# A change to a kernel

A Trainium2 kernel in raw Bass. Each change is traced through the code before it is run; then its result is given, and at the end why.

## The inputs

The reference program's inputs, by name, type and shape:

~~~text
L0_attn_x: float32 [8, 512, 128]
L0_attn_W_qkv: float32 [128, 384]
L0_ffn_gate_weight: float32 [32, 128]
L0_ffn_e_score_correction_bias: float32 [32]
L0_ffn_experts_gate_up: float32 [32, 128, 128]
L0_ffn_experts_down: float32 [32, 128, 64]
L0_ffn_shared_gate_w: float32 [128, 128]
L0_ffn_shared_up_w: float32 [128, 128]
L0_ffn_shared_down_w: float32 [128, 128]
L1_attn_q_w: float32 [128, 128]
L1_attn_q_b: float32 [128]
L1_attn_k_w: float32 [128, 128]
L1_attn_k_b: float32 [128]
L1_attn_v_w: float32 [128, 128]
L1_attn_v_b: float32 [128]
L1_attn_o_w: float32 [128, 128]
L1_attn_o_b: float32 [128]
L1_attn_qn_scale: float32 [128]
L1_attn_kn_scale: float32 [128]
L1_ffn_w_gate: int32 [384, 128]
L1_ffn_w_up: int32 [384, 128]
L1_ffn_w_down: int32 [128, 384]
~~~

## The kernel

This version passes the check below. Parts that the changes do not touch are left out, as marked.

~~~python
import math
from contextlib import ExitStack
import concourse.bass as bass
from concourse import mybir
F32 = mybir.dt.float32
F32R = mybir.dt.float32r
BF16 = mybir.dt.bfloat16
U32 = mybir.dt.uint32
I32 = mybir.dt.int32
ALU = mybir.AluOpType
ACT = mybir.ActivationFunctionType
AX = mybir.AxisListType
P = 128
NB = 8
T = 512
NT = T // P
H = 16
HD = P // H
HG = 4
NG = H // HG
CT = P // HG
PER_O = 2
NO = NG // PER_O
SLOT = CT // PER_O
PARTS = 3
# ... lines 26 to 28 left out
HALF = P // 2
PAIR_DIMS = HD // 2
UN = 2
NU = NG * NT * (HG // UN)
PSLOTS = 4
NE = NG * NT
E = 32
EI = 64
NPAIR = E // 2
FF = NPAIR + 1
TOPG, TOPK, NGRP = 4, 6, 8
ROUTE_SCALE = 2.5
# ... lines 41 to 45 left out
WEIGHT_SCALE = 1.0 / 127.0
S1_N = H * NT
FB = 3
LATE = 8
WARM = (5, 2, 3)
# ... lines 51 to 57 stand in the diff
LOOP_U = 11
LOOP_U1 = 14
V1_AT, RMS_AT, SCALE_AT = 10, 14, 19
FRONT_AT = (16, 21, 24, 28)
FIRST_AT, V_FIRST_AT = (2, 4, 6, 9), 13
FFN_W_AT = range(18, 30)
# ... lines 64 to 70 stand in the diff
def exists(turn, b):
    if not isinstance(b, int):
        return True
# ... lines 74 to 81 stand in the diff
def turn_before(turn, b):
    order = TURNS[:TURNS.index(turn)]
    for back in range(2):
        for t in reversed(order):
            if BANK[t] == BANK[turn] and exists(t, b - back):
                return t, back
# ... lines 88 to 94 left out
def is_first(b):
    return isinstance(b, int) and b == 0
def is_last(b):
    return isinstance(b, int) and b == NB - 1
def layernorm_buffers(ctx, nc, name):
    def sb(n, shape):
        return ctx.enter_context(nc.sbuf_tensor(f"{name}_{n}", shape, F32))
    def sem(n):
        return ctx.enter_context(nc.semaphore(f"{name}_{n}"))
# ... lines 104 to 113 left out
def layernorm_apply(nc, dve, g, ln, b, y):
    X = g["X"]
    dve.wait_ge(ln["pool"], 2 * b + 2)
    for k in range(NT):
        ins = nc.vector.tensor_scalar(X[:, b, k, :], y[:, k, :], ln["mv"][:, k, 0:1], ln["rstd"][:, k:k + 1],
                                      ALU.subtract, ALU.mult)
    ins.then_inc(ln["x_done"], 1)
def layernorm_apply_pool(nc, pool, g, ln, b, y, gate=None):
# ... lines 122 to 127 left out
        nc.gpsimd.tensor_tensor(gate[:, :], g["zero"][:, :], g["zero"][:, :], ALU.add)
    nc.gpsimd.tensor_tensor(g["X"][:, b, :, :], y[:, :, :], ln["rstd"][:, :].unsqueeze(2).broadcast_to(spread),
                            ALU.mult).then_inc(ln["x_done"], 1)
def layernorm_pool(nc, pool, g, ln, b):
    pool.wait_ge(ln["dve"], 2 * NT * (b + 1))
    nc.gpsimd.tensor_tensor(ln["ve"][:, :], ln["mv"][:, :, 1], g["eps"][:, :], ALU.add).then_inc(ln["pool"], 1)
    pool.wait_ge(ln["pool"], 2 * b + 1)
    nc.gpsimd.tensor_tensor(ln["rstd"][:, :], ln["ve"][:, :], g["neg_half"][:, :], ALU.pow).then_inc(ln["pool"], 1)
def v_tiles(flat):
    return flat[:, SLOT:].rearrange("p (k h c) -> p k h c", k=NT, h=H)
# ... lines 138 to 142 left out
def outputs_of(att, n):
    size = PER_O * HG * HD
    return att[:, :, n * size:(n + 1) * size].rearrange("p k (q j c) -> p k j q c", q=PER_O, j=HG)
def divide_outputs(nc, att, n, o, rec, done):
    to, spread = outputs_of(att, n), [P, NT, HG, HD]
    for q in range(PER_O):
        ins = nc.vector.tensor_tensor(to[:, :, :, q, :], o[:, :, :, q, 0:HD],
                                      rec[:, :, :, q].unsqueeze(3).broadcast_to(spread), ALU.mult)
    ins.then_inc(done, 1)
def scale_turned(nc, dve, turned, rec, rows, n, ready, value, rec_done, done):
    parts = turned[:, :].rearrange("p (k q c) -> p k q c", q=PER_O, c=SLOT)
    dve.wait_ge(ready, value)
    nc.vector.tensor_scalar_add(rec[:, :, :], parts[:, :, :, HD], RENORM_EPS).then_inc(rec_done, 1)
# ... lines 156 to 166 left out
def write_first_pairs(sp, scratch, parts, n, done):
    dst = scratch.rearrange("r p t -> p r t")
    for k in range(2):
        src = parts[:, n, 0:2, :] if n == 0 else parts[:, n, 1 + k:2 + k, :].broadcast_to([P, 2, T])
        sp.dma_start(dst[:, 2 * k:2 * k + 2, :], src).then_inc(done, 16)
def write_last_pairs(sp, scratch, parts, n, done):
    dst = scratch.rearrange("r p t -> p r t")
    sp.dma_start(dst[:, 4:6, :], parts[:, n, 0:3:2, :]).then_inc(done, 16)
def write_pairs(sp, scratch, parts, n, done):
    write_first_pairs(sp, scratch, parts, n, done)
    write_last_pairs(sp, scratch, parts, n, done)
def read_pairs(sp, scratch, dst, grp, done, halves=range(2)):
# ... lines 179 to 192 stand in the diff
    eng.wait_ge(split, 3 * k + 3)
    ops.tensor_tensor(parts[:, last, :], rest, parts[:, 1, :], ALU.subtract).then_inc(parts_done, 1)
def walk(eng, units, loop_u=LOOP_U, lead=True):
# ... lines 196 to 198 left out
    with eng.Fori(0, (NB - 2) // 2) as i:
# ... lines 200 to 205 left out
def attention0(outer, nc, g, x_t, w_qkv, select, load_more, more_in, e, m, wide):
    X, ident = g["X"], g["ident"]
    scratch = [[nc.dram_tensor(f"parts_{n}{i}", [PAIRS, P, T], BF16).ap() for i in range(2)] for n in "qk"]
    with ExitStack() as ctx:
        def sb(name, shape, dt=F32):
            return ctx.enter_context(nc.sbuf_tensor("a0_" + name, shape, dt))
        def sem(name):
            return outer.enter_context(nc.semaphore("a0_" + name))
        def at_top(name, shape, at):
            return nc.alloc_sbuf_tensor_at("a0_" + name, shape, F32 if at >= 2 * HH * T * 2 else BF16, offset=wide + at)
        w = sb("w", [P, 3, P])
        xt = [sb(f"xt{i}", [P, T]) for i in range(2)]
        size = HH * T * 2
        qs = [at_top("qs0", [P, HH, T], 0), sb("qs1", [P, HH, T], BF16)]
# ... lines 220 to 226 stand in the diff
        sel = prob[:, PSLOTS - 1, :, :].rearrange("p i t -> p (i t)").bitcast(BF16)[:, 0:2 * PARTS * PLACED * (HALF + QKR)]
        sel = sel.rearrange("p (n a j m) -> p n a j m", n=2, a=PARTS, j=PLACED)
        pool_gate = sb("pool_gate", [P, 1])
        nmax = sb("nmax", [P, 2, 2, HH * NT // 2])
        mrest = sb("mrest", [P, 2, HH * NT // 2])
        msplit = sb("msplit", [P, 2, PARTS, HH * NT // 2], BF16)
        mparts = sb("mparts", [HH * NT * PARTS, P], BF16)
        identb = sb("identb", [P, P], BF16)
        rec, att, ln = e["rec"], e["y"], e["ln0"]
# ... lines 236 to 245 stand in the diff
        first_out = [sem(f"first_out{n}") for n in "qk"]
        first_done, first_high, first_rest, first_mid, first_low = (
            sem("first_" + n) for n in ("done", "high", "rest", "mid", "low"))
        select_in, placed = sem("select_in"), [sem(f"placed{j}") for j in range(PLACED)]
        s1_done, max_done = sem("s1_done"), sem("max_done")
        mt_done, mt_chain, mt_parts, mt_copied = (sem(f"mt_{n}") for n in ("done", "chain", "parts", "copied"))
        s2_done, exp_done, pv_done = sem("s2_done"), sem("exp_done"), sem("pv_done")
        o_taken, ot_done, rec_done, att_done, sum_done = (
            sem(n) for n in ("o_taken", "ot_done", "rec_done", "att_done", "sum_done"))
        S2_C, EXP_C, PV_C, O_C, OT_C, ATT_C = NU, 2, PSLOTS // 2, 1, 2, 1
        PARTS_C, OUT_C, MAX_C, MP_C = 2, 6 * 16, 2 * 16, 2
# ... lines 257 to 262 stand in the diff
            return ps_f[0:HH * NT * PARTS, BANK[f"max{half_no}"], :].bitcast(BF16)[:, 0:P]
# ... lines 264 to 271 stand in the diff
                    write_pairs(sp, scratch[n][p], parts, n, parts_out)
            def first_stacks():
                for n in range(2):
                    sp.wait_ge(first_mid, 2 * n + 2)
                    write_first_pairs(sp, scratch[n][0], parts, n, first_out[n])
                    sp.wait_ge(first_low, 2 * n + 2)
                    write_last_pairs(sp, scratch[n][0], parts, n, first_out[n])
# ... lines 279 to 282 left out
            def ones_rows(i):
                for half in range(2):
                    src = bass.AP(tensor=g["fill"].tensor, offset=0, ap=[[0, PARTS], [1, HH * T]])
                    sp.dma_start(ks[i][HALF * half + QKR:HALF * half + MXR, :, :], src).then_inc(fill_in, 16)
# ... lines 287 to 291 left out
            def max_rows(b, p, half_no):
                sp.wait_ge(mt_copied, 2 * b + half_no + 1)
                for i in range(2):
# ... lines 295 to 303 stand in the diff
                    stack(b + 1, 1 - p, NG - 1, True)
                if qk_on:
                    parts_to_dram(b + 2, p)
                if fore:
                    max_rows(b + 1, 1 - p, 0)
                if qk_on:
# ... lines 310 to 324 stand in the diff
            sp.wait_ge(parts_out, 2 * OUT_C + OUT_C)
            for grp in range(NG - 1):
# ... lines 327 to 335 left out
        @block.scalar
        def _(act):
# ... lines 338 to 349 stand in the diff
            def take_max(b, half_no):
                k = 2 * b + half_no
                act.wait_ge(max_in, MAX_C * k + MAX_C)
                take(mparts[:, :], turned_max(half_no), mt_done, k + 1, mt_copied)
            def units(b, p, u0, u1, qk_on, fore, back, tail):
                for u in range(u0, u1):
                    if back:
                        act.wait_ge(s2_done, NU * b + u + 1 + S2_C)
                        if u % 2 == 0:
                            act.wait_ge(pv_done, NE * b + u // 2 - PSLOTS // 2 + 1 + PV_C)
                        nc.scalar.activation(prob[:, u % PSLOTS, :, :], ps_s[:, u % 2, :, :], ACT.Exp,
                                             scale=float(P) ** -0.5).then_inc(exp_done, 1)
                    for second in range(2):
# ... lines 363 to 384 stand in the diff
                    nc.scalar.activation(parts[:, n, 2 * n, in_half(i)], ps_s[:, n, i, 0:T // 2],
                                         ACT.Copy).then_inc(first_high, 1)
                for i in range(2):
                    act.wait_ge(first_rest, 2 * n + i + 1)
                    nc.scalar.activation(parts[:, n, 1, in_half(i)], rest[:, n, in_half(i)],
                                         ACT.Copy).then_inc(first_mid, 1)
            for k, (n, j) in enumerate(((0, 0), (0, 1), (1, 1))):
                act.wait_ge(first_done, 4 + (1, 3, 4)[k])
# ... lines 393 to 398 stand in the diff
        @block.tensor
        def _(pe):
            pe.sem_inc(s2_done, S2_C)
            pe.sem_inc(pv_done, PV_C)
            pe.sem_inc(ot_done, OT_C)
            def warm_up(count):
                columns = identb[:, :].unsqueeze(1).broadcast_to([P, NT, P])
# ... lines 406 to 408 left out
            warm_up(WARM[0])
            pe.wait_ge(w_in, 16)
# ... lines 411 to 426 stand in the diff
                    pe.wait_ge(placed[h // 2], 2)
                if n % (S1_N // NG) == 0:
                    pe.wait_ge(stack_in[h // HG], 64 * (b + 1))
                nc.tensor.matmul(ps_f[:, bank, :], stack_rows(qs[p], h, QKR)[:, qt * P:(qt + 1) * P],
                                 stack_rows(ks[p], h, QKR), start=True, stop=True).then_inc(s1_done, 1)
            def free_bank(b, t):
                before = turn_before(t, b)
                if before is None:
                    return
# ... lines 436 to 445 stand in the diff
                    pe.wait_ge(att_done, NO * (b - 1) + (int(t[1]) + 1) % NO + ATT_C)
            def take_turn(b, p, t, qk_on, fore, back, tail):
                if isinstance(t, int):
                    if back if t < LATE else fore:
# ... lines 450 to 463 stand in the diff
                        turn_max(b, 0)
                elif t == "max1":
                    if back:
                        free_bank(b, t)
                        turn_max(b - 1, 1)
                elif t == "o1":
                    if tail:
                        free_bank(b, t)
                        turn_o(b - 2, NO - 1)
                elif back:
# ... lines 474 to 477 left out
                    else:
                        free_bank(b, t)
                    turn_o(b - 1, int(t[1]))
            def s2(b, p, u):
# ... lines 482 to 487 stand in the diff
                for i in range(UN):
                    h = grp * HG + pair * UN + i
                    mm = nc.tensor.matmul(ps_s[:, u % 2, i, :], stack_rows(ks[p], h, MXR)[:, kt * P:(kt + 1) * P],
                                          stack_rows(qs[p], h, MXR), start=True, stop=True)
                mm.then_inc(s2_done, 1)
            def pv(b, p, e):
                grp, kt = e // NT, e % NT
                if e == 0:
                    pe.wait_ge(v_taken, b + 1)
# ... lines 497 to 510 left out
            def units(b, p, u0, u1, qk_on, fore, back, tail):
                for u in range(u0, u1):
                    if back:
                        s2(b, p, u)
                    for second in range(2):
                        if second and u % 2 and (back if u > 1 else tail):
                            if u > 1:
                                pv(b, p, u // 2 - 1)
                            else:
# ... lines 520 to 526 stand in the diff
                            pe.wait_ge(max_done, S1_N * NB)
                            pe.wait_ge(mt_copied, 2 * NB)
                            pe.wait_ge(att_done, NO * b + ATT_C)
                        if u == X_AT0[NB - 2]:
                            pe.wait_ge(ln["x_done"], NB)
                        front.tensor(pe, u)
            pe.wait_ge(xt_in[0], 16)
            for n in range(2):
# ... lines 535 to 542 stand in the diff
            pe.wait_ge(first_rest, 4)
            for j in range(PLACED):
                for n in range(2):
# ... lines 546 to 548 left out
                    for k, a in enumerate((2 * n, 1, 2 - 2 * n)):
                        mm = nc.tensor.matmul(ps_s[0:HALF + QKR, n, j, :], sel[:, n, a, j, :], parts[:, n, a, :],
# ... lines 551 to 557 left out
        def _(dve):
            dve.sem_inc(max_in, MAX_C)
            dve.sem_inc(ln["x_done"], 1)
            dve.sem_inc(att_done, ATT_C)
            dve.wait_ge(g["consts_in"], 16)
            nc.vector.tensor_copy(identb[:, :], ident[:, :]).then_inc(cleared, 1)
            for i in range(2):
                nc.vector.memset(v_tiles(va[i])[:, :, :, HD + 1:CT], 0.0)
                nc.vector.memset(va[i][:, 0:SLOT], 0.0).then_inc(cleared, 1)
                nc.vector.memset(v_tiles(va[i])[:, :, :, HD:HD + 1], 1.0).then_inc(cleared, 1)
# ... lines 568 to 575 left out
            def divide(b, n):
# ... lines 577 to 581 left out
                nc.vector.reciprocal(rec[:, :, :, :], o[:, :, :, :, HD]).then_inc(rec_done, 1)
# ... lines 583 to 587 left out
            def units(b, p, u0, u1, qk_on, fore, back, tail):
                for u in range(u0, u1):
                    for second in range(2):
                        for t in turns_of(u, second):
# ... lines 592 to 597 left out
                            if isinstance(t, int) and (back if t < LATE else fore):
                                reduce_max(*score_of(t, b), BANK[t])
                    if is_last(b):
                        front.vector(dve, u)
            for n in range(2):
                for i in range(2):
                    dve.wait_ge(first_high, 2 * n + i + 1)
                    nc.vector.tensor_tensor(rest[:, n, in_half(i)], ps_s[:, n, i, 0:T // 2],
                                            parts[:, n, 2 * n, in_half(i)], ALU.subtract).then_inc(first_rest, 1)
                for i in range(2):
# ... lines 608 to 615 stand in the diff
        @block.gpsimd
        def _(pool):
            pool.sem_inc(parts_done, 2 + PARTS_C)
            pool.sem_inc(parts_out, 2 * OUT_C)
            pool.sem_inc(split, 6)
            pool.sem_inc(mt_parts, MP_C)
            def split_max(b, half_no):
                k = 2 * b + half_no
                src = nmax[:, half_no, :, :]
                zero = g["zero"][:, :].unsqueeze(2).broadcast_to(list(mrest.shape))
                pool.wait_ge(mt_done, k)
                pool.wait_ge(max_done, S1_N * b + S1_N // 2 * (half_no + 1))
                nc.gpsimd.tensor_tensor(msplit[:, :, 0, :], src, zero, ALU.add).then_inc(mt_chain, 1)
                pool.wait_ge(mt_chain, 3 * k + 1)
                nc.gpsimd.tensor_tensor(mrest[:, :, :], src, msplit[:, :, 0, :], ALU.subtract).then_inc(mt_chain, 1)
                pool.wait_ge(mt_chain, 3 * k + 2)
                nc.gpsimd.tensor_tensor(msplit[:, :, 1, :], mrest[:, :, :], zero, ALU.add).then_inc(mt_chain, 1)
# ... lines 633 to 635 left out
            def add_x(b):
                pool.wait_ge(att_done, NO * (b + 1) + ATT_C)
                nc.gpsimd.tensor_tensor(att[:, :, :], att[:, :, :], X[:, b, :, :], ALU.add).then_inc(sum_done, 1)
            def split_qk(b, n):
                if isinstance(b, int) and b == 1:
# ... lines 641 to 649 stand in the diff
                if u0 == 0 and is_first(b):
                    front.split_weight(pool, 0)
                if u0 == 0 and tail:
                    add_x(b - 1)
                    layernorm_pool(nc, pool, g, ln, b - 1)
                    layernorm_apply_pool(nc, pool, g, ln, b - 1, att, pool_gate)
                if u1 == NU and qk_on:
                    split_qk(b + 2, 0)
                    split_qk(b + 2, 1)
# ... lines 659 to 669 stand in the diff
                        front.split_weight(pool, 5)
                if u1 == NU and is_last(b):
                    front.gpsimd(pool)
# ... lines 673 to 679 left out
class Front:
    def __init__(self, nc, g, m, ps_x, ps_l, xt):
        self.nc, self.g, self.m, self.ps_x, self.ps_l, self.xt = nc, g, m, ps_x, ps_l, xt
# ... lines 683 to 706 left out
    def scalar(self, act, u):
        if u == EXP_AT:
            act.wait_ge(self.m["l_taken"], 2)
            logits = self.g["exp_logits"][:, 0:2 * NT, :]
            self.nc.scalar.activation(logits, logits, ACT.Exp, scale=-1.0).then_inc(self.m["exp_done"], 1)
    def scalar_end(self, act):
        act.wait_ge(self.m["l_taken"], NB - 1)
        logits = self.g["exp_logits"][:, 2 * NT:(NB - 1) * NT, :]
        self.nc.scalar.activation(logits, logits, ACT.Exp, scale=-1.0).then_inc(self.m["exp_done"], 1)
    def vector(self, dve, u):
# ... lines 717 to 720 left out
        if u - 2 in X_AT0:
            b = X_AT0.index(u - 2)
            dve.wait_ge(m["l_done"], b + 1)
            nc.vector.tensor_copy(g["exp_logits"][:, b * NT:(b + 1) * NT, :],
                                  self.ps_l[:, 0:NT * E].rearrange("p (k e) -> p k e", e=E)).then_inc(m["l_taken"], 1)
# ... lines 726 to 747 left out
            nc.vector.tensor_copy(m["ct"][:, :], self.ps_x[0:E, :]).then_inc(m["ct_taken"], 1)
# ... lines 749 to 753 left out
    def gpsimd(self, pool):
        nc, m = self.nc, self.m
        for i, b in enumerate(X_POOL):
            xt = self.xt[b % 2][:, :]
# ... lines 758 to 762 left out
    def split_weight(self, pool, k):
        nc, m, n = self.nc, self.m, k // 2
        raw, hi, lo = (m[name][n][:, :, :] for name in ("raw", "hi", "lo"))
        if k % 2 == 0:
            zero = self.g["zero"][:, :].unsqueeze(2).broadcast_to([P, FF, P])
# ... lines 768 to 778 left out
class FirstOutput:
# ... lines 780 to 818 left out
    def vector(self, dve, ps, j):
        nc, e, m, rec, att = self.nc, self.e, self.m, self.rec, self.att
        last = NO * NB - 1
# ... lines 822 to 846 left out
def attention1_early(ctx, nc, first, wide):
    def sem(name):
        return ctx.enter_context(nc.semaphore("a1_" + name))
# ... lines 850 to 875 left out
PARTS_C, OUT_C, R_C, FN = 2, 6 * 16, 1, 4
# ... lines 877 to 880 left out
def rotary_product(nc, turned, ps, bias, cos, sin, third):
    if third == 0:
        return nc.vector.scalar_tensor_tensor(turned[:, 0, :], ps, bias, cos[:, :], ALU.add, ALU.mult)
    to, src = ((0, HALF), (HALF, 0))[third - 1]
    return nc.vector.scalar_tensor_tensor(turned[to:to + HALF, 1, :], ps[src:src + HALF, :], bias[src:src + HALF, :],
                                          sin[src:src + HALF, :], ALU.add, ALU.mult)
def rotary_products(nc, turned, ps, bias, cos, sin, taken):
    for third in range(3):
        ins = rotary_product(nc, turned, ps, bias, cos, sin, third)
    ins.then_inc(taken, 1)
class Head:
# ... lines 892 to 917 left out
    def scalar(self, act, k):
# ... lines 919 to 925 left out
        for n in range(2):
            hi = 2 * n
# ... lines 928 to 933 left out
    def vector_first(self, dve, k):
# ... lines 935 to 939 left out
        for n in range(2):
            hi, lo = 2 * n, 2 - 2 * n
            if k - 1 - HEAD_QK[n] in range(3):
# ... lines 943 to 946 left out
                ins = rotary_product(nc, turned, self.ps_t, c["bqk"][:, n:n + 1], c["cos"], c["sin"], third)
# ... lines 948 to 951 left out
                nc.vector.tensor_tensor(e["qk"][:, n, :], turned[:, 0, :], turned[:, 1, :],
                                        ALU.add).then_inc(e["rope_done"], 1)
# ... lines 954 to 957 left out
                nc.vector.tensor_tensor(e["rest"][:, :], e["qk"][:, n, :], e["parts"][:, n, hi, :],
                                        ALU.subtract).then_inc(e["head"][n], 1)
            if k == HEAD_PARTS[n] + 2:
                dve.wait_ge(e["head"][n], 3)
                nc.vector.tensor_tensor(e["parts"][:, n, lo, :], e["rest"][:, :], e["parts"][:, n, 1, :],
                                        ALU.subtract).then_inc(e["parts_done"], 1)
# ... lines 964 to 1019 left out
def read_weights(sp, m, row, j):
    for i in range(2):
        src = m["r"]["weights"][bass.ds(row + i, 1), :].broadcast_to([EI, T])
# ... lines 1023 to 1032 left out
def attention1(ctx, nc, g, c, e, xh, xl, ff):
    X, ident = g["X"], g["ident"]
    with ExitStack() as inner:
        def sb(name, shape, dt=F32):
            return ctx.enter_context(nc.sbuf_tensor("a1_" + name, shape, dt))
        def sem(name):
            return ctx.enter_context(nc.semaphore("a1_" + name))
        w, bqk, norm_scale, vb, ob, cos, sin = (c[n] for n in ATT1_SHAPES)
        xb, xr, ms, rr, xrh, xrl, wh, wl, turned, qk, rest, parts = (
# ... lines 1042 to 1045 left out
        xt = [e["xt0"], sb("xt1", [P, T])]
        qs = [e["qs0"], sb("qs1", [P, HH, T], BF16)]
        ks = [e["ks0"], sb("ks1", [P, HH, T], BF16)]
        va = [sb(f"va{i}", [P, SLOT + NT * H * CT]) for i in range(2)]
        prob = sb("prob", [P, PSLOTS, UN, T])
# ... lines 1051 to 1053 left out
        ps_s = inner.enter_context(nc.psum_tensor("a1_ps_s", [P, 2, UN, T], F32))
        ps_f = inner.enter_context(nc.psum_tensor("a1_ps_f", [P, 2, T], F32))
        ps_o = inner.enter_context(nc.psum_tensor("a1_ps_o", [P, T], F32))
        ps_t = inner.enter_context(nc.psum_tensor("a1_ps_t", [P, NT, P], F32))
        x_step, x_pow, xr_done, xrh_done, f_done, f_taken, rope_done, split, parts_done, parts_out, stack_in = (
            e[n] for n in ("x_step", "x_pow", "xr_done", "xrh_done", "f_done", "f_taken", "rope_done", "split",
                           "parts_done", "parts_out", "stack_in"))
        cleared, v_done, v_taken = sem("cleared"), sem("v_done"), sem("v_taken")
# ... lines 1062 to 1101 left out
        def _(pe):
            pe.sem_inc(s2_done, S2_C)
            pe.sem_inc(pv_done, PV_C)
            def v_product(b, p):
                pe.wait_ge(f_taken, FN * (b + 1))
                for kt in range(NT):
                    mm = nc.tensor.matmul(ps_f[:, 1, kt * P:(kt + 1) * P], xt[p][:, kt * P:(kt + 1) * P],
                                          w[:, 2, :], start=True, stop=True)
                mm.then_inc(v_done, 1)
            def front_use(b, p, k, v_too):
# ... lines 1112 to 1119 left out
                if k < 2:
                    src = (xb, xr)[k]
# ... lines 1122 to 1230 left out
            def take_v(b, p):
                if not isinstance(b, int) or b >= 2:
                    dve.wait_ge(pv_done, NE * (b - 1) + PV_C)
                if isinstance(b, int) and b < 2:
                    dve.wait_ge(cleared, 2 * b + 2)
                dve.wait_ge(v_done, b + 1)
                nc.vector.tensor_tensor(v_tiles(va[p])[:, :, :, 0:HD],
                                        ps_f[:, 1, :].rearrange("p (k h d) -> p k h d", k=NT, h=H),
                                        vb[:, :].rearrange("p (h d) -> p h d", h=H).unsqueeze(1).broadcast_to(
                                            [P, NT, H, HD]), ALU.add).then_inc(v_taken, 1)
# ... lines 1241 to 1343 left out
        last = NO * NB - 1
# ... lines 1345 to 1385 left out
    def sb(name, shape):
        return ctx.enter_context(nc.sbuf_tensor("g_" + name, shape, F32))
    def sem(name):
        return ctx.enter_context(nc.semaphore(name))
    return {"X": sb("X", [P, NB, NT, P]), "ident": sb("ident", [P, P]), "eps": sb("eps", [P, NT]),
            "neg_half": sb("neg_half", [P, NT]), "zero": sb("zero", [P, 1]), "x": x, "fill": fill, "ident_in": ident_in,
            "x_in": sem("x_in"), "x_out": sem("x_out"), "consts_in": sem("consts_in"), "consts": sem("consts")}
# ... lines 1393 to 1404 left out
    def sb(name, shape, dt=F32):
        return ctx.enter_context(nc.sbuf_tensor("r_" + name, shape, dt))
# ... lines 1407 to 1435 left out
        ins = v.tensor_scalar(e1[:, :, :], g["exp_logits"][:, bass.ds(b * NT, NT), :], 1.0, None, ALU.add)
    elif k == 1:
        ins = v.reciprocal(score[:, :, :], e1[:, :, :])
    elif k == 2:
        ins = v.tensor_tensor(sfc[:, :, :], score[:, :, :], g["bias"][:, :].unsqueeze(1).broadcast_to([P, NT, E]),
                              ALU.add)
    elif k == 3:
        ins = v.tensor_reduce(r["gmax"][:, :, :], sfc[:, :, :].rearrange(groups, g=NGRP), AX.X, ALU.max)
    elif k == 4:
        ins = largest(r["gmax"])
    elif k == 5:
        ins = v.tensor_copy(r["gneed"][:, :, 0:TOPG], r["top"][:, :, 0:TOPG])
    elif k == 6:
        ins = take_out(r["gleft"], r["gneed"], r["gmax"])
    elif k == 7:
        sfc_g = sfc[:, :, :].rearrange(groups, g=NGRP)
        ins = v.scalar_tensor_tensor(sfc_g, r["gleft"][:, :, :].unsqueeze(3).broadcast_to([P, NT, NGRP, E // NGRP]),
                                     TAKEN, sfc_g, ALU.is_equal, ALU.mult)
    elif k == 8:
        ins = largest(sfc)
    elif k == 9:
        ins = v.tensor_copy(r["need"][:, :, 0:TOPK], r["top"][:, :, 0:TOPK])
    elif k == 10:
        ins = take_out(r["left"], r["need"], sfc)
    elif k == 11:
        ins = v.scalar_tensor_tensor(score[:, :, :], r["left"][:, :, :], TAKEN, score[:, :, :], ALU.is_equal, ALU.mult)
    elif k == 12:
        ins = v.tensor_reduce(den[:, :], score[:, :, :], AX.X, ALU.add)
    elif k == 13:
        ins = v.tensor_scalar_add(den[:, :], den[:, :], 1e-20)
    elif k == 14:
        ins = v.reciprocal(den[:, :], den[:, :])
    elif k == 15:
        ins = v.scalar_tensor_tensor(score[:, :, :], score[:, :, :], ROUTE_SCALE,
                                     den[:, :].unsqueeze(2).broadcast_to([P, NT, E]), ALU.mult, ALU.mult)
    ins.then_inc(vec, 1)
def feed_forward(nc, g, name, n_un, xh, xl, wg, wu, wd, m, first, after):
    with ExitStack() as ctx:
        def sb(n, shape, dt=F32):
            return ctx.enter_context(nc.sbuf_tensor(f"{name}_{n}", shape, dt))
        def sem(n):
            return ctx.enter_context(nc.semaphore(f"{name}_{n}"))
# ... lines 1478 to 1516 left out
        bank = lambda j: j % RG
# ... lines 1518 to 1579 left out
        def _(pe):
            pe.sem_inc(d_done, C)
            def product(dst, w, x_parts, j):
                hi, lo = x_parts
# ... lines 1584 to 1609 left out
            def turn(b):
# ... lines 1611 to 1779 left out
                pool.sem_inc(head.e["parts_done"], PARTS_C)
                pool.sem_inc(head.e["parts_out"], OUT_C)
                pool.sem_inc(head.e["split"], 6)
            walk(pool, step)
def last_stage(nc, g, last, prepared, xh, xl, wg, wu, wd, out):
    with ExitStack() as ctx:
        def sb(n, shape, dt=F32):
            return ctx.enter_context(nc.sbuf_tensor("ff_" + n, shape, dt))
        def sem(n):
            return ctx.enter_context(nc.semaphore("ff_" + n))
        X = g["X"]
# ... lines 1791 to 1798 left out
        ps = ctx.enter_context(nc.psum_tensor("ff_ps", [P, 8, T], F32))
# ... lines 1800 to 1821 left out
        def _(pe):
# ... lines 1823 to 1851 left out
            def turn(b):
# ... lines 1853 to 1895 left out
        def _(dve):
# ... lines 1897 to 1910 left out
            def apply_last():
                b = NB - 1
                dve.wait_ge(ln_last["pool"], 2)
                for k in range(NT):
                    ins = nc.vector.tensor_scalar(X[:, b, k, :], tiles(b)[:, k, :], ln_last["mv"][:, k, 0:1],
# ... lines 1916 to 1951 left out
def prepare_ffn_weights(nc, dve, ff, w, n):
    done = ff["done"]
    _, ints, hi, lo = ff["weights"][n // 4]
    if n:
        dve.wait_ge(done, n)
    if n % 4 == 0:
        ins = nc.vector.tensor_copy(w, ints[:, :, :])
    elif n % 4 == 1:
        ins = nc.vector.tensor_scalar(w, w, WEIGHT_SCALE, None, ALU.mult)
    elif n % 4 == 2:
        ins = nc.vector.tensor_copy(hi[:, :, :], w)
    else:
        ins = nc.vector.tensor_tensor(lo[:, :, :], w, hi[:, :, :], ALU.subtract)
    ins.then_inc(done, 1)
def program(nc, ident, fill, x, x_t, w_qkv, select, gate_t, bias, wg, wu, wd, w1, b1, v_b, o_b, qn, kn, cos, sin,
            fg, fu, fd, out):
    with ExitStack() as ctx:
        g = shared(ctx, nc, x, ident, fill)
        c1 = {n: ctx.enter_context(nc.sbuf_tensor("a1_" + n, shape, F32)) for n, shape in ATT1_SHAPES.items()}
        c1_in = ctx.enter_context(nc.semaphore("a1_in"))
        wide = nc.sbuf_usable_end // 32 * 32 - 2 * NB * T * 4 - SLOT * 4
        raw_at = nc.sbuf_base
        raw = [ctx.enter_context(nc.sbuf_tensor(f"moe_w{n}", [P, FF, P], F32)) for n in "gud"]
# ... lines 1975 to 1977 left out
        with ExitStack() as part:
            def sb(name, shape, dt=F32, ctx=part):
                return ctx.enter_context(nc.sbuf_tensor(name, shape, dt))
# ... lines 1981 to 1988 stand in the diff
                                for i, n in enumerate("hl"))
            for name in ("w_split", "x_turned", "x_copied", "x_hi", "x_free", "x_split", "l_done", "l_taken", "exp_done",
                         "ct_turned", "ct_taken", "c_out"):
                m[name] = sem(name)
            m["cw"] = nc.alloc_sbuf_tensor_at("moe_cw", [P, RC, T], F32, offset=wide - RC * T * 4)
            m["cw_in"] = [sem(f"cw_in{i}") for i in range(RC)]
            moe_in = sem("in")
            def load_moe(sp):
                for dst, src, done in zip(raw, (wg, wu, wd), m["w_in"]):
                    sp.dma_start(dst[:, :, :], src).then_inc(done, 16)
                sp.dma_start(m["gate"][:, :], gate_t).then_inc(moe_in, 16)
                sp.dma_start(g["bias"][:, :], bass.AP(tensor=bias.tensor, offset=0,
                                                      ap=[[0, P], [1, E]])).then_inc(moe_in, 16)
            def load_attention1(sp):
                for dst, src in ((c1["w"][:, :, :], w1), (c1["bqk"][:, :], b1), (c1["cos"][:, :], cos),
# ... lines 2004 to 2007 left out
                    sp.dma_start(dst, src).then_inc(c1_in, 16)
# ... lines 2009 to 2017 left out
            first = attention0(part, nc, g, x_t, w_qkv, select, load_more, all_in, early, m, wide)
            feed_forward(nc, g, "moe", FF, m["xh"], m["xl"], *zip(m["hi"], m["lo"]), m, first, (early, c1))
        with ExitStack() as part:
            def sb(name, shape, dt=F32):
                return part.enter_context(nc.sbuf_tensor(name, shape, dt))
            shape = [P, NH3, P]
            ff = {"in": part.enter_context(nc.semaphore("ff_in")), "done": part.enter_context(nc.semaphore("ff_done")),
# ... lines 2025 to 2027 left out
            last = attention1(part, nc, g, c1, early, xh, xl, ff)
# ... lines 2029 to 2094 left out
~~~

## The check

Each version is built for the chip and then run in the instruction-level simulator with its race detector on. The run must end, and the outputs must be finite and agree with the reference within bounds. A version can fail by a data race, a semaphore race, a deadlock, NaN or inf, wrong values, a read of memory that it has not written, or a refusal by the build. The simulator fills memory that was never written with NaN and refuses most reads of bytes that still belong to an earlier tile.

## Change 1, to the kernel above

~~~diff
--- before.py
+++ after.py
@@ -51,7 +51,10 @@
 PLACED = 2
 RC, CW_EARLY = 8, 3
 HH = H // 2
-V_AT, Q_AT, K_AT = 16, 25, 33
+V_AT = 16
+EARLY = [("q", 1), ("k", 1), ("v", 0), ("v", 1)] + [(name, b) for b in range(2, NB) for name in "qkv"]
+EARLY_U = 5
+EARLY_BANKS = 4
 MT_AT = (47, 11)
 OT_AT = (46, 9)
 STATS_AT = 16
@@ -64,7 +67,7 @@
 OUT_AT, SCALED_AT, PROJECT_AT, NORM1_AT, X_AT = 2, (2, 20), (2, 6), 9, 13
 ATT1_SHAPES = {"w": [P, 3 + NO, P], "bqk": [P, 2], "norm_scale": [P, 2], "vb": [P, P], "ob": [P, P], "cos": [P, T],
                "sin": [P, T]}
-GUEST_AT = {"v": V_AT, "q": Q_AT, "k": K_AT, "max0": MT_AT[0], "max1": MT_AT[1],
+GUEST_AT = {"max0": MT_AT[0], "max1": MT_AT[1],
             "o0": OT_AT[0], "o1": OT_AT[1]}
 TURNS = [t for n in range(S1_N) for t in [g for g, at in GUEST_AT.items() if at == n] + [n]]
 BANK = {t: i % FB for i, t in enumerate(TURNS)}
@@ -74,8 +77,7 @@
     if isinstance(turn, int):
         first, last = (1, NB) if turn < LATE else (0, NB - 1)
     else:
-        first, last = {"q": (0, NB - 2), "k": (0, NB - 2), "v": (0, NB - 1), "max0": (0, NB - 1),
-                       "o1": (2, NB)}.get(turn, (1, NB))
+        first, last = {"max0": (0, NB - 1), "o1": (2, NB)}.get(turn, (1, NB))
     return first <= b <= last
 def score_of(turn, b):
     return (b, turn + S1_N - LATE) if turn < LATE else (b + 1, turn - LATE)
@@ -179,14 +181,18 @@
     for i in halves:
         src = bass.AP(tensor=scratch.tensor, offset=(i * HH + 2 * grp) * T, ap=[[H * T, QKR], [1, 2 * T]])
         sp.dma_start(dst[HALF * i:HALF * i + QKR, 2 * grp:2 * grp + 2, :], src).then_inc(done, 16)
-def split_in_parts(eng, ops, src, rest, parts, k, split, parts_done, zero=None):
+def split_in_parts(eng, ops, src, rest, parts, k, split, parts_done, zero=None, gate=None):
     first, last = (0, 2) if k % 2 == 0 else (2, 0)
     def copy(dst, a):
         if zero is None:
             return ops.tensor_copy(dst, a)
         return ops.tensor_tensor(dst, a, zero, ALU.add)
+    if gate is not None:
+        ops.tensor_tensor(gate[:, :], zero[:, 0:1], zero[:, 0:1], ALU.add)
     copy(parts[:, first, :], src).then_inc(split, 1)
     eng.wait_ge(split, 3 * k + 1)
+    if gate is not None:
+        ops.tensor_tensor(gate[:, :], zero[:, 0:1], zero[:, 0:1], ALU.add)
     ops.tensor_tensor(rest, src, parts[:, first, :], ALU.subtract).then_inc(split, 1)
     eng.wait_ge(split, 3 * k + 2)
     copy(parts[:, 1, :], rest).then_inc(split, 1)
@@ -220,7 +226,7 @@
         ks = [at_top("ks0", [P, HH, T], size), sb("ks1", [P, HH, T], BF16)]
         v_size = SLOT + NT * H * CT
         va = [at_top("va0", [P, v_size], 2 * size), sb("va1", [P, v_size])]
-        qk, rest = (at_top(name, [P, 2, T], 2 * size + v_size * 4 + i * 2 * T * 4) for i, name in enumerate(("qk", "rest")))
+        rest = at_top("rest", [P, 2, T], 2 * size + v_size * 4 + 2 * T * 4)
         parts = e["parts0"]
         prob = sb("prob", [P, PSLOTS, UN, T])
         osb = [sb("osb0", [P, T]), e["dsb"]]
@@ -236,10 +242,9 @@
         ps_s = ctx.enter_context(nc.psum_tensor("a0_ps_s", [P, 2, UN, T], F32))
         ps_f = ctx.enter_context(nc.psum_tensor("a0_ps_f", [P, FB, T], F32))
         ps_o = ctx.enter_context(nc.psum_tensor("a0_ps_o", [P, T], F32))
-        w_in, x_in, xt_in = sem("w_in"), g["x_in"], [sem(f"xt_in{i}") for i in range(2)]
+        w_in, x_in, xt_in = sem("w_in"), g["x_in"], [sem(f"xt_in{i}") for i in range(NB // 2 + 1)]
         cleared = sem("cleared")
-        q_done, k_done, v_done = sem("q_done"), sem("k_done"), sem("v_done")
-        q_taken, k_taken, v_taken = sem("q_taken"), sem("k_taken"), sem("v_taken")
+        early_done, early_taken, v_taken = sem("early_done"), sem("early_taken"), sem("v_taken")
         split, parts_done = sem("split"), sem("parts_done")
         parts_out, fill_in, max_in = sem("parts_out"), sem("fill_in"), sem("max_in")
         stack_in = [sem(f"stack_in{i}") for i in range(NG)]
@@ -257,6 +262,10 @@
         def out_bank(b, n):
             return 0 if is_last(b) else BANK[f"o{n}"]
         front = Front(nc, g, m, ps_f[:, 1, :], ps_f[:, 2, :], xt)
+        def early_x(b):
+            return xt[b][:, :] if b < 2 else prob[:, (b - 2) // UN, (b - 2) % UN, :]
+        def early_bank(j):
+            return ps_s[:, j % EARLY_BANKS // UN, j % UN, :]
         def in_half(i):
             return slice(i * T // 2, (i + 1) * T // 2)
         def turned_max(half_no):
@@ -264,8 +273,11 @@
         block = g["block"]
         @block.sync
         def _(sp):
-            def load_xt(b, p):
-                sp.dma_start(xt[p][:, :], x_t[:, bass.ds(b * T, T)]).then_inc(xt_in[p], 16)
+            def load_xt(b):
+                sp.dma_start(xt[b][:, :], x_t[:, b * T:(b + 1) * T]).then_inc(xt_in[b], 16)
+            def load_two(b):
+                sp.dma_start(prob[:, b // 2 - 1, :, :].rearrange("p i t -> p (i t)"),
+                             x_t[:, b * T:(b + 2) * T]).then_inc(xt_in[b // 2 + 1], 16)
             def parts_to_dram(b, p):
                 for n in range(2):
                     sp.wait_ge(parts_done, 2 * b + n + 1 + PARTS_C)
@@ -295,9 +307,6 @@
                     sp.dma_start(qs[p][HALF * i + QKR:HALF * i + MXR, half_no * HH // 2:(half_no + 1) * HH // 2, :],
                                  mparts[i * PARTS * HH * NT // 2:(i + 1) * PARTS * HH * NT // 2, :]).then_inc(max_in, 16)
             def step(b, p, qk_on, fore, back):
-                if qk_on:
-                    sp.wait_ge(v_done, b + 1)
-                    load_xt(b + 2, p)
                 if back:
                     max_rows(b, p, 1)
                 if fore and back:
@@ -310,15 +319,18 @@
                     sp.wait_ge(parts_out, OUT_C * (b + 3) + OUT_C)
                     for grp in range(NG - 1):
                         stack(b + 2, p, grp, True)
-            load_xt(0, 0)
+            load_xt(0)
             sp.dma_start(w[:, :, :], w_qkv.rearrange("d (a c) -> d a c", a=3)).then_inc(w_in, 16)
             sp.dma_start(sel, select.rearrange("d (n a j m) -> d n a j m", n=2, a=PARTS, j=PLACED)).then_inc(select_in, 16)
-            load_xt(1, 1)
+            load_xt(1)
             ones_rows(1)
+            load_two(2)
             first_stacks()
             for j in range(PLACED):
                 sp.wait_ge(placed[j], 2)
             ones_rows(0)
+            load_two(4)
+            load_two(6)
             sp.dma_start(X[:, :, :, :], g["x"].rearrange("b (k p) d -> p b k d", p=P)).then_inc(x_in, 16)
             parts_to_dram(1, 1)
             max_rows(0, 0, 0)
@@ -338,12 +350,21 @@
             def take(dst, src, ready, value, done):
                 act.wait_ge(ready, value)
                 nc.scalar.activation(dst, src, ACT.Copy).then_inc(done, 1)
-            def take_v(b, p):
-                take(v_tiles(va[p])[:, :, :, 0:HD],
-                     ps_f[:, BANK["v"], :].rearrange("p (k h d) -> p k h d", k=NT, h=H), v_done, b + 1, v_taken)
-            def take_qk(b, n):
-                act.wait_ge(parts_done, 2 * b + n - 1 + PARTS_C)
-                take(qk[:, n, :], ps_f[:, BANK["qk"[n]], :], (q_done, k_done)[n], b + 1, (q_taken, k_taken)[n])
+            def head_tiles(tile):
+                return tile.rearrange("p (k h d) -> p k h d", k=NT, h=H)
+            def place_v(b, p):
+                nc.scalar.activation(v_tiles(va[p])[:, :, :, 0:HD], head_tiles(m["early_v"][:, b - 2, :]),
+                                     ACT.Copy).then_inc(v_taken, 1)
+            def take_early(j):
+                name, b = EARLY[j]
+                act.wait_ge(early_done, j + 1)
+                if name == "v" and b < 2:
+                    ins = nc.scalar.activation(v_tiles(va[b])[:, :, :, 0:HD], head_tiles(early_bank(j)), ACT.Copy)
+                elif name == "v":
+                    ins = nc.scalar.activation(m["early_v"][:, b - 2, :], early_bank(j), ACT.Copy)
+                else:
+                    ins = nc.scalar.activation(m["early_qk"][:, b - 1, "qk".index(name), :], early_bank(j), ACT.Copy)
+                ins.then_inc(early_taken, 1)
             def take_o(b, n):
                 act.wait_ge(ot_done, NO * b + n - 1 + OT_C)
                 take(osb[n][:, :], ps_o[:, :], pv_done, NE * b + PER_O * NT * (n + 1) + PV_C, o_taken)
@@ -363,22 +384,20 @@
                         if second and u % 16 == 1 and (back if u > 16 else tail):
                             take_o(*((b, u // 16 - 1) if u > 16 else (b - 1, NO - 1)))
                         for t in turns_of(u, second):
-                            if fore and t == "v":
-                                take_v(b + 1, 1 - p)
-                            if qk_on and t == "q":
-                                take_qk(b + 2, 0)
-                            if qk_on and t == "k":
-                                take_qk(b + 2, 1)
+                            if fore and back and t == V_AT and not is_first(b):
+                                place_v(b + 1, 1 - p)
                             if fore and t == "max0":
                                 take_max(b + 1, 0)
                             if back and t == "max1":
                                 take_max(b, 1)
+                    if not back and u - EARLY_U in range(len(EARLY)):
+                        take_early(u - EARLY_U)
                     if is_last(b):
                         front.scalar(act, u)
             act.sem_inc(exp_done, EXP_C)
             act.sem_inc(o_taken, O_C)
             act.wait_ge(g["consts"], 3)
-            nc.scalar.activation(prob[:, 0, 0, 0:1], g["zero"][:, :], ACT.Exp)
+            nc.scalar.activation(prob[:, PSLOTS - 1, UN - 1, T - 1:T], g["zero"][:, :], ACT.Exp)
             for n in range(2):
                 for i in range(2):
                     act.wait_ge(first_done, 2 * n + i + 1)
@@ -393,6 +412,7 @@
                 nc.scalar.activation((qs, ks)[n][0][0:HALF + QKR, j, :], ps_s[0:HALF + QKR, n, j, :],
                                      ACT.Copy).then_inc(placed[j], 1)
             act.wait_ge(cleared, 5)
+            act.sem_inc(v_taken, 2)
             walk(act, units)
             front.scalar_end(act)
             take_o(NB - 1, NO - 1)
@@ -411,16 +431,19 @@
             def turn_max(b, half_no):
                 pe.wait_ge(mt_parts, 2 * b + half_no + 1 + MP_C)
                 nc.tensor.transpose(turned_max(half_no), msplit[:, :, :, :], identb[:, :]).then_inc(mt_done, 1)
-            def v_product(b, p):
-                pe.wait_ge(xt_in[p], 8 * (b - p) + 16)
-                for kt in range(NT):
-                    mm = nc.tensor.matmul(ps_f[:, BANK["v"], kt * P:(kt + 1) * P], xt[p][:, kt * P:(kt + 1) * P],
-                                          w[:, 2, :], start=True, stop=True)
-                mm.then_inc(v_done, 1)
-            def qk_product(b, p, n):
-                pe.wait_ge(xt_in[p], 8 * (b - p) + 16)
-                nc.tensor.matmul(ps_f[:, BANK["qk"[n]], :], w[:, n, :], xt[p][:, :], start=True,
-                                 stop=True).then_inc((q_done, k_done)[n], 1)
+            def early_product(j):
+                name, b = EARLY[j]
+                if b == 1 or b % 2 == 0:
+                    pe.wait_ge(xt_in[b if b < 2 else b // 2 + 1], 16)
+                if j >= EARLY_BANKS:
+                    pe.wait_ge(early_taken, j - EARLY_BANKS + 1)
+                if name == "v":
+                    for kt in range(NT):
+                        mm = nc.tensor.matmul(early_bank(j)[:, kt * P:(kt + 1) * P], early_x(b)[:, kt * P:(kt + 1) * P],
+                                              w[:, 2, :], start=True, stop=True)
+                else:
+                    mm = nc.tensor.matmul(early_bank(j), w[:, "qk".index(name), :], early_x(b), start=True, stop=True)
+                mm.then_inc(early_done, 1)
             def s1(b, p, n, bank):
                 h, qt = s1_place(n)
                 if is_first(b) and n in range(0, PLACED * 2 * NT, 2 * NT):
@@ -436,10 +459,6 @@
                 t, b = before[0], b - before[1]
                 if isinstance(t, int):
                     pe.wait_ge(max_done, S1_N * b + t - LATE + 1)
-                elif t in "qk":
-                    pe.wait_ge(q_taken if t == "q" else k_taken, b + 2)
-                elif t == "v":
-                    pe.wait_ge(v_taken, b + 1)
                 elif t in ("max0", "max1"):
                     pe.wait_ge(mt_copied, 2 * b + (t == "max0"))
                 else:
@@ -450,14 +469,6 @@
                         free_bank(b, t)
                         score_b, n = score_of(t, b - 1)
                         s1(score_b, 1 - p if t < LATE else p, n, BANK[t])
-                elif t == "v":
-                    if fore:
-                        free_bank(b, t)
-                        v_product(b, p)
-                elif t in "qk":
-                    if qk_on:
-                        free_bank(b, t)
-                        qk_product(b + 1, 1 - p, "qk".index(t))
                 elif t == "max0":
                     if fore:
                         free_bank(b, t)
@@ -482,6 +493,7 @@
                 grp, kt, pair = u // (2 * NT), u // 2 % NT, u % 2
                 if is_first(b) and u == 0:
                     pe.wait_ge(fill_in, 4 * 16)
+                    pe.wait_ge(early_taken, len(EARLY))
                 if u in (0, NU // 2):
                     pe.wait_ge(max_in, MAX_C * (2 * b + u // (NU // 2) + 1) + MAX_C)
                 pe.wait_ge(exp_done, NU * b + u - 1 + EXP_C)
@@ -520,7 +532,9 @@
                                 pv(b - 1, 1 - p, NE - 1)
                         for t in turns_of(u, second):
                             take_turn(b + 1, 1 - p, t, qk_on, fore, back, tail)
-                    if not back and 2 * u >= LATE:
+                    if not back and u - EARLY_U in range(len(EARLY)):
+                        early_product(u - EARLY_U)
+                    elif not back and 2 * u >= LATE:
                         warm_up(WARM[2])
                     if is_last(b):
                         if u == X_AT0[0]:
@@ -535,8 +549,6 @@
                 for i in range(2):
                     nc.tensor.matmul(ps_s[:, n, i, 0:T // 2], w[:, n, :], xt[0][:, in_half(i)], start=True,
                                      stop=True).then_inc(first_done, 1)
-            pe.sem_inc(q_done, 1)
-            pe.sem_inc(k_done, 1)
             pe.sem_inc(stack_in[0], 64)
             warm_up(WARM[1])
             pe.wait_ge(select_in, 16)
@@ -608,8 +620,6 @@
                     dve.wait_ge(first_mid, 2 * n + i + 1)
                     nc.vector.tensor_tensor(parts[:, n, 2 - 2 * n, in_half(i)], rest[:, n, in_half(i)],
                                             parts[:, n, 1, in_half(i)], ALU.subtract).then_inc(first_low, 1)
-            dve.sem_inc(q_taken, 1)
-            dve.sem_inc(k_taken, 1)
             dve.wait_ge(first_done, 4 + 2)
             nc.vector.tensor_copy(ks[0][0:HALF + QKR, 0, :], ps_s[0:HALF + QKR, 1, 0, :]).then_inc(placed[0], 1)
             walk(dve, units)
@@ -641,9 +651,10 @@
                     pool.wait_ge(first_out[0], OUT_C // 2)
                     pool.wait_ge(first_out[1], OUT_C // 2)
                 pool.wait_ge(parts_out, OUT_C * b + OUT_C)
-                pool.wait_ge((q_taken, k_taken)[n], b + 1)
-                split_in_parts(pool, nc.gpsimd, qk[:, n, :], rest[:, n, :], parts[:, n, :, :], 2 * b + n, split,
-                               parts_done, g["zero"][:, :].broadcast_to([P, T]))
+                if isinstance(b, int) and b == 1:
+                    pool.wait_ge(early_taken, n + 1)
+                split_in_parts(pool, nc.gpsimd, m["early_qk"][:, b - 1, n, :], rest[:, n, :], parts[:, n, :, :], 2 * b + n, split,
+                               parts_done, g["zero"][:, :].broadcast_to([P, T]), pool_gate)
             def units(b, p, u0, u1, qk_on, fore, back, tail):
                 if u0 == 0 and back:
                     split_max(b, 1)
@@ -659,11 +670,13 @@
                 if u1 == NU and fore:
                     if isinstance(b, int) and b == NB - 2:
                         pool.wait_ge(ln["x_done"], NB - 1)
+                        pool.wait_ge(v_taken, NB)
                         front.split_weight(pool, 1)
                         front.split_weight(pool, 2)
                     split_max(b + 1, 0)
                     if isinstance(b, int) and b < 0:
                         pool.wait_ge(x_in, 16)
+                        pool.wait_ge(early_taken, len(EARLY))
                     if isinstance(b, int) and b == NB - 2:
                         front.split_weight(pool, 3)
                         front.split_weight(pool, 4)
@@ -1981,8 +1994,13 @@
             def sem(name):
                 return part.enter_context(nc.semaphore("moe_" + name))
             g["bias"], g["exp_logits"] = sb("moe_bias", [P, E]), sb("moe_exp", [P, NB * NT, E])
-            m = {"raw": raw, "gate": sb("router_gate", [P, E]), "mark": sb("moe_mark", [P, 1]), "ct": sb("moe_ct", [E, T]),
-                 "hi": [sb(f"moe_whi{n}", [P, FF, P], F32R) for n in "gud"],
+            gate, mark, ct = sb("router_gate", [P, E]), sb("moe_mark", [P, 1]), sb("moe_ct", [E, T])
+            first_hi = sb("moe_whig", [P, FF, P], F32R)
+            early_at = nc.sbuf_base
+            m = {"raw": raw, "gate": gate, "mark": mark, "ct": ct,
+                 "early_qk": nc.alloc_sbuf_tensor_at("a0_early_qk", [P, NB - 1, 2, T], F32, offset=early_at),
+                 "early_v": nc.alloc_sbuf_tensor_at("a0_early_v", [P, NB - 2, T], F32, offset=early_at + (NB - 1) * 2 * T * 4),
+                 "hi": [first_hi] + [sb(f"moe_whi{n}", [P, FF, P], F32R) for n in "ud"],
                  "lo": [sb(f"moe_wlo{n}", [P, FF, P], F32R) for n in "gud"],
                  "r": router_buffers(part, nc, g), "w_in": [sem(f"w_in{n}") for n in "gud"]}
             m["xh"], m["xl"] = (nc.alloc_sbuf_tensor_at(f"moe_x{n}", [P, NB, T], F32R, offset=wide + i * NB * T * 4)
~~~

### Trace

1. Inventory, in diff order.
 - Constants: `V_AT` stays 16, `Q_AT`/`K_AT` go, and `EARLY` has 4 + 6*3 = 22 entries. `EARLY_U` is 5 and `EARLY_BANKS` is 4.
 - `GUEST_AT` and `exists` lose q, k and v, so `TURNS` and `BANK` are recomputed.
 - `split_in_parts` gains `gate`.
 - `qk` is removed; `rest` keeps its address.
 - `xt_in` has 5 semaphores. `early_done` and `early_taken` replace five semaphores.
 - `early_x` reads xt or prob slots 0 to 2. `early_bank` uses the four banks of `ps_s`.
 - SP: `load_two(2/4/6)` is added and the per-step loads go.
 - ACT: `place_v` and `take_early` are added, the dummy Exp target moves, and `v_taken` is raised by 2.
 - PE: `early_product` replaces the two product functions; `free_bank` and `take_turn` lose branches; s2 gains a wait.
 - DVE: two sem_incs go.
 - Pool: `split_qk` reads `early_qk`, with new waits on `early_taken` and `v_taken`.
 - Program: `early_qk` and `early_v` alias the weight parts.

2. Does the aliased space fit? `early_qk` is 7*2*512*4 = 28672 bytes and `early_v` is 6*512*4 = 12288, total 40960. Each weight part is 17*128*4 = 8704, and the five allocated after `early_at` make 43520. The region is covered. `first_hi`, written by `split_weight(pool, 0)` during batch 0, lies outside it.

3. Who overwrites it later? `split_weight(pool, 1)` and those after run at b = 6, after `wait_ge(v_taken, NB)`. v_taken is 2 plus place_v for batches 2 to 7, which is 8. The Pool reads of `early_qk` end with `split_qk(7, 1)` at b = 5, and the waits on `split` after both reads close that.

4. Is `place_v` run exactly six times? Turn 16 belongs to u = 8 if each unit holds two score turns, which `2 * u >= LATE` supports (`turns_of` is not printed). u = 8 is below `LOOP_U` = 11; if the unprinted part of walk peels batch 0 up to there, b is a plain 0 and `not is_first(b)` skips it. Batches b = 1..6 place 2..7, at early_v indices 0..5.

5. Does `place_v(b + 1, 1 - p)` overwrite a va that pv still reads? The v_done wait is gone. At u = 1 ACT runs `take_o(b - 1, 1)`, which waits pv_done at NE*(b-1) + 16 + PV_C. That covers every pv of batch b-1, so va[1-p] is free by u = 8.

6. v_taken is raised by 2 before v0 and v1 are written. pv(0) would pass early, but s2 at b = 0, u = 0 waits `early_taken >= 22` on the same PE queue. ACT then waits s2_done before exp, so its own later reads of `early_v` also follow those completions.

7. Inputs in prob: load_two(2), (4), (6) write slots 0, 1, 2, and `early_x(7)` is slot 2, half 1. `sel` is in slot 3. The dummy Exp writes the last fp32 of slot 3; sel takes 12*(64+QKR) bf16 of 2048, so it stays clear unless QKR exceeds 106. The first exp write to slot 0 follows s2, hence all 22 products. xt_in waits: j=0 waits xt_in[1], v0 waits xt_in[0], even batches wait xt_in[2..4], and odd batches follow their even partner.

8. Pool: split_qk(1, n) waits `early_taken >= n + 1`, matching q1 and k1. Batches 2 onward follow the lead wait for 22. The placing matmuls that read parts precede early product 0 on PE, and matmuls complete in order, so overwriting parts is ordered. The gate instructions write a private [P,1] and read zero, legal SBUF operands for Pool.

9. PSUM reuse inside the early series: j=4 waits early_taken 1, and in general j waits j-3. Banks (0,0), (0,1), (1,0), (1,1) rotate correctly.

10. Who used `ps_s` before j = 0..3? The placing products write `ps_s[0:HALF + QKR, n, j, :]`, j outer and n inner, giving first_done 5, 6, 7, 8 for (0,0), (1,0), (0,1), (1,1). ACT copies (0,0), (0,1), (1,1) and DVE copies (1,0). Each copy raises placed[j].

11. Which PE wait frees each bank? PE waits `placed[h // 2] >= 2` only at n = 0 and n = 8 of batch 0. By `score_of`, these are turns 8 and 16, at u = 4 and u = 8.
 - u = 4: placed[0] = 2, so banks (0,0) and (1,0) are free.
 - u = 5: early product 0 writes (0,0). Closed.
 - u = 6: early product 1, ("k", 1), writes `ps_s[:, 0, 1, :]`. Its previous reader is the ACT copy to qs[0] slot 1, announced only by placed[1].
 - u = 7: product 2 writes (1,0). Closed by placed[0].
 - u = 8: turn 16 waits placed[1], then product 3 writes (1,1). Closed.

12. Does anything else order u = 6 after that ACT copy? Product 1 waits `xt_in[1]`, a load issued by SP before `first_stacks`. `j >= EARLY_BANKS` is false. Turns 11 to 13 wait max_done through `free_bank`; those come from DVE reductions fed by s1_done, and DVE's own prelude touches only (1,0). stack_in[0] is raised by PE itself. The placed[0] wait covers ACT's (0,0) copy, which precedes the (0,1) copy in ACT's queue and says nothing of the latter finishing. SP does wait for placed[1], but PE meets loads issued behind that wait only at xt_in[3], for batch 4. No printed edge exists. PE lines 551 to 557 are not printed and could hold a wait before the walk.

13. In the old code the first `ps_s` writer after placing was s2 at b = 0, well past the n = 8 wait. The move brought the writer ahead of it. A PE write and an ACT read of one bank and quadrant at once is a PSUM collision, and as data it is a write after read with no order.

14. Deadlock look: SP's load_two(4) needs placed, raised before ACT's walk. PE at q4 has passed placed[1]. ACT's `take_early` follows PE unit by unit. Nothing circular appears.

15. Weighing: space, aliasing, counts and va reuse close. The one open access is early product 1 on bank (0,1) at u = 6, against ACT's copy behind placed[1]. The copy will often finish in time, so values may be right, but a race detector should report the unordered pair. The forecast is a data race, with the unprinted PE lines as the remaining doubt.

Verdict before the run: it fails with a data race (chance of passing: 27 in 100).

### Result

The version failed with a data race.

~~~text
PsumBankConflict: PSUM bank conflict (core 0): PE WRITE(a0_ps_s) and the earlier Activation READ(a0_ps_s) both use PSUM bank 1, partitions 0-31, and nothing orders them: the earlier instruction is Activation instruction #11 and engine PE is only synchronized with Activation instructions through #10.
Prior Instruction I-357 : ACT Activation wait:S[a0_first_done]>=7 out=[dt.bfloat16@a0_qs0_76_set+512:[[4096, 112], [1, 512]]] in=[dt.float32@a0_ps_s_set+512:[[2048, 112], [1, 512]], 0, 1, 0] func=ActivationFunctionType.Copy  update:S[a0_placed1]++1
Current Instruction I-1104 :  PE Matmult wait:S[a0_xt_in1]>=16 out=[dt.float32@a0_ps_s_set+512:[[2048, 128], [1, 512]]] in=[dt.float32@a0_xt1_set:[[512, 128], [1, 512]], dt.float32@a0_w_set+128:[[384, 128], [1, 128]]] start_tensor_calc=True stop_tensor_calc=True tile_size=(128, 128) tile_position=(0, 0)  update:S[a0_early_done]++1
~~~

## Trying a fix

Steps 11 to 13 found this fault. PE I-1104 is early product 1, waiting only `a0_xt_in1`; ACT I-357, #11, is the (0,1) copy announced by `a0_placed1`. A repair can supply `placed[1] >= 2` before that product; `early_product` covers all four first bank uses.

~~~diff
--- before.py
+++ after.py
@@ -436,5 +436,7 @@
                 if b == 1 or b % 2 == 0:
                     pe.wait_ge(xt_in[b if b < 2 else b // 2 + 1], 16)
-                if j >= EARLY_BANKS:
+                if j < EARLY_BANKS:
+                    pe.wait_ge(placed[j % UN], 2)
+                else:
                     pe.wait_ge(early_taken, j - EARLY_BANKS + 1)
                 if name == "v":
~~~

Banks 0 to 3 now wait `placed[0]`, `placed[1]`, `placed[0]`, `placed[1]`, matching the second index of `early_bank`. Each semaphore gets exactly two increments, all from ACT and DVE preludes fed by placing products already issued, so no deadlock should arise. The added waits change no count or memory. The remaining risk is a fault that the first stop hid, likely in the weight aliases, the `va` reuse or left-out lines. Chance of passing: 80 in 100.

The patched version failed with a data race.

~~~text
RaceCondition: Single-core race (core 0)
WRITE(a0_pool_gate) without proper synchronization with prior op WRITE(a0_pool_gate) which is Pool instruction #54, but this WRITE is only synchronized with Pool instructions through #53.
Prior Instruction I-4322 :  PL TensorTensor wait:S[a0_ln_centred]>=R[Pool_tmp_4204] out=[dt.float32@a0_pool_gate_set:[[1, 128], [1, 1]]] in=[dt.float32@g_zero_set:[[1, 128], [1, 1]], dt.float32@g_zero_set:[[1, 128], [1, 1]]] op=AluOpType.add 
Current Instruction I-4331 :  PL TensorTensor wait:S[a0_parts_out]>=R[Pool_tmp_4328] out=[dt.float32@a0_pool_gate_set:[[1, 128], [1, 1]]] in=[dt.float32@g_zero_set:[[1, 128], [0, 1]], dt.float32@g_zero_set:[[1, 128], [0, 1]]] op=AluOpType.add 
~~~

### A second try, on top of the first

The first fault is gone; another one that it hid now shows. I-4322, Pool #54, writes `a0_pool_gate` in `layernorm_apply_pool`. I-4331 is the first gate write of `split_in_parts`, to which the change passes `pool_gate`. It waits `parts_out`, which says nothing of #54, so order is known only through #53. Later gates follow waits on `split`. The multiply behind the LayerNorm gate raises `x_done`. With the seed of 1, its value after batch b-1's LayerNorm is b+1, and `split_qk` then receives b+2, so its own argument must wait for `b - 1`. This wait supplies the missing completion without another SBUF tensor or a removed gate. It is skipped for batch 1, before any LayerNorm; batch 2 is met by the seed.

~~~diff
--- before.py
+++ after.py
@@ -653,4 +653,6 @@
                     pool.wait_ge(first_out[0], OUT_C // 2)
                     pool.wait_ge(first_out[1], OUT_C // 2)
+                if not isinstance(b, int) or b > 1:
+                    pool.wait_ge(ln["x_done"], b - 1)
                 pool.wait_ge(parts_out, OUT_C * b + OUT_C)
                 if isinstance(b, int) and b == 1:
~~~

The `x_done` increment stands on the multiply after the first gate write, so waiting for it covers #54. The count agrees with the printed `NB - 1` wait at b = 6. Pool issued that multiply before this wait, so no deadlock should follow, and later increments come after the wait. Remaining risks are the left-out lines of `walk`, which fix the looped values of b, and another fault hidden behind this stop, such as the weight aliases. Chance of passing: 77 in 100.

The patched version passed the check.

The run confirms both orders in the simulator; the patched version was not run on a chip. The patch cures both stops. The second wait is wider than the reported pair: it also holds `split_qk` until the multiply, which does not write the gate, has finished. In the printed code it protects no value, since nothing printed reads the gate; it supplies the order that the detector asks for. Neither n = 1's `x_done` wait nor those on `placed` for j = 0, 2 and 3 adds a needed edge. A separate gate tensor for `split_in_parts` would also remove the reported pair.

## Why change 1 failed

The first rule is on the Trainium skill's PSUM page: two engines on one bank and quadrant must be ordered. An overlap gives a collision error and wrong reads, so a run on a chip can go wrong; whether these two overlap there was not run. Before the change the first printed `ps_s` writer after placing was `s2` of batch 0, behind the n = 8 wait; where `warm_up` writes is left out.

The second rule is the race detector's: even on Pool, two writes of the same bytes need an explicit drain between them or a wait that reaches the earlier write, through its own completion or that of a later compute instruction of Pool. Before the change only `layernorm_apply_pool` wrote `pool_gate`; sharing it with `split_in_parts` brought a second writer. The skill's GPSIMD page says that consecutive Pool instructions are no barrier between cores. Here both gates cover the same partitions and write the same sum of zeros, and no printed line reads the gate, so the printed code shows no wrong value from this pair.

The trace in hindsight. The forecast was right. Steps 11 and 12 decided the first fault.

Step 8, "a private [P,1]": `pool_gate` also goes to `layernorm_apply_pool`. That slip passed over the second fault, which the first one hid until it was mended.

Step 12, "Turns 11 to 13 wait max_done": of the turns up to 13 in the lead pass, 10, 11 and 12 wait (on 8, 9 and 10); 13 finds no existing predecessor.

Step 12, "DVE's own prelude touches only (1,0)": its subtractions read `ps_s[:, n, i, 0:T // 2]`, all four banks; only its placing copy is (1,0).

The two points of step 12 do not change the PSUM pair. Two turns per unit and the content of lines 551 to 557 rested on left-out code; the first message settles that those lines gave no wait covering the copy. The patched version's pass bears out, within this check, the closings of space, aliases and `va` reuse.

To carry over. When PSUM writes are moved earlier into banks that a prologue still drains, check each bank's last reader on every engine against a wait the writer has already passed; a semaphore for one copy does not cover the next copy in the same queue. When a scratch tile is handed to a second user, check its writes against the first user's in the same way, even on one engine.
